# Start-up of the projection phase: the first two row tiles projected in plain fp32, with new staging for weights, x and adjacency chunks

A Trainium2 kernel in raw Bass, reviewed for correctness before it was run.

## The reference

~~~python
import numpy as np
import jax
import jax.numpy as jnp
def _softmax(x, axis=-1):
    return jax.nn.softmax(x, axis=axis)
def _gelu(x):
    return jax.nn.gelu(x, approximate=True)
def _silu(x):
    return jax.nn.silu(x)
def _sigmoid(x):
    return jax.nn.sigmoid(x)
def _layernorm(x, axis=-1, eps=1e-5):
    m = jnp.mean(x, axis=axis, keepdims=True)
    v = jnp.var(x, axis=axis, keepdims=True)
    return (x - m) / jnp.sqrt(v + eps)
def _scatter_add(tgt, idx, src, axis=0):
    return tgt.at[idx].add(src)
def _segment_sum(src, seg, n):
    return jax.ops.segment_sum(src, seg, n)
kernel_name = 'mk_adj_resnorm_d1_adj_512_8852c8'
def setup_inputs(seed: int = 0):
    np.random.seed(seed)
    _w = jnp.asarray
    def _rec_inputs():
        import jax
        import jax.numpy as jnp
        _gk = jax.random.key(seed)
        x = -0.000929 + 1 * jax.random.normal(jax.random.fold_in(_gk, 1), (8, 2048, 512), jnp.float32)
        _a = jax.random.bernoulli(jax.random.fold_in(_gk, 2), 0.0078125, (2048, 2048))
        adj = _a.astype(jnp.int32)
        return x, adj
    x, adj = _rec_inputs()
    def _L0_gnn_setup():
        import jax, jax.numpy as jnp
        import numpy as np
        B, K, DIN, DOUT = (32, 64, 512, 512)
        key = jax.random.key(seed)
        k1, k2, k3, k4 = jax.random.split(key, 4)
        x = jax.random.normal(k1, (B, K, DIN), dtype=jnp.float32)
        adj = jax.random.randint(k2, (K, K), 0, 2, dtype=jnp.int32)
        W = jax.random.normal(k3, (DOUT, 2 * DIN), dtype=jnp.float32) * 0.02
        b = jax.random.normal(k4, (DOUT,), dtype=jnp.float32) * 0.02
        return {'x': x, 'adj': adj, 'W': W, 'b': b}
    _L0_gnn_all = _L0_gnn_setup()
    _L0_gnn_in = {k: v for k, v in _L0_gnn_all.items() if k in ('W', 'b', )}
    del _L0_gnn_all
    return {
        "x": x,
        "adj": adj,
        "L0_gnn_W": _L0_gnn_in["W"],
        "L0_gnn_b": _L0_gnn_in["b"],
    }
def reference(x, adj, L0_gnn_W, L0_gnn_b):
    import jax
    import jax.numpy as jnp
    def _L0_gnn_ref(x, adj, W, b):
        import jax, jax.numpy as jnp
        import numpy as np
        B, K, DIN, DOUT = (32, 64, 512, 512)
        Din = x.shape[-1]
        Wi, Wj = (W[:, :Din], W[:, Din:])
        mi = jnp.einsum('bkd,od->bko', x, Wi)
        mj = jnp.einsum('bkd,od->bko', x, Wj)
        a = adj.astype(x.dtype)
        deg = a.sum(axis=1)
        out = deg[None, :, None] * (mi + b) + jnp.einsum('ij,bjo->bio', a, mj)
        return out
    x = _layernorm(x + _L0_gnn_ref(x, adj, L0_gnn_W, L0_gnn_b), axis=-1)
    return x
_drawn_inputs = setup_inputs
def setup_inputs(seed=0):
    import zlib
    import numpy as np
    out = dict(_drawn_inputs(seed))
    spreads = {}
    factors = {}
    for name, (base, spread) in spreads.items():
        noise = np.random.default_rng([zlib.crc32(name.encode()), seed]).standard_normal(out[name].shape)
        drawn = base * np.exp(spread * noise) if base else spread * noise
        out[name] = jnp.asarray(drawn.astype(out[name].dtype))
    for name, factor in factors.items():
        out[name] = (out[name] * factor).astype(out[name].dtype)
    return out
~~~

## The kernel before

This version passed the check below.

~~~python
import concourse.bass as bass
from concourse import mybir
from contextlib import ExitStack
def bass_adj_resnorm(nc, x, xt, adjt, wt, b, out):
    fp32 = mybir.dt.float32
    fp32r = mybir.dt.float32r
    bf16 = mybir.dt.bfloat16
    i32 = mybir.dt.int32
    u32 = mybir.dt.uint32
    i8 = mybir.dt.int8
    ALU = mybir.AluOpType
    ACT = mybir.ActivationFunctionType
    AX = mybir.AxisListType
    NB, N, D = x.shape
    DO = wt.shape[2]
    P = 128
    NT = N // P
    DK = D // P
    IB = N // DO
    TPB = DO // P
    GT = 4
    AB = 4
    NG = NT // GT
    NP = NT // 2
    TILES = NB * NT
    WARM_UP = 48
    LN = 7
    EPS = 1e-5
    HI_BITS = 0xFFFFF000
    S = 4096.0
    x_tiles = x.rearrange("b (t p) d -> (b t) p d", p=P)
    out_tiles = out.rearrange("b (t p) d -> (b t) p d", p=P)
    ctx = ExitStack()
    with ctx:
        def sb(name, shape, dt):
            return ctx.enter_context(nc.sbuf_tensor(name, shape, dt))
        def pb(name):
            return ctx.enter_context(nc.psum_tensor(name, [P, 512], fp32))
        def sem(name):
            return ctx.enter_context(nc.semaphore(name))
        mi_dram = nc.dram_tensor("mi_dram", [TILES, P, DO], fp32, kind="Internal").ap()
        adjT8 = sb("adjT8", [P, NT, N], i8)
        adjT = [sb(f"adjT{s}", [P, NT, P], fp32r) for s in range(2)]
        mj_hi = sb("mj_hi", [P, NT, DO], fp32r)
        mj_lo = sb("mj_lo", [P, NT, DO], fp32r)
        W_hi = sb("W_hi", [P, 2 * DK, DO], fp32r)
        W_lo = sb("W_lo", [P, 2 * DK, DO], fp32r)
        W_df = sb("W_df", [P, 2 * DK, DO], fp32r)
        x_raw = [sb(f"x_raw{s}", [P, D], fp32) for s in range(2)]
        x_top = sb("x_top", [P, D], fp32)
        x_hi = [sb(f"x_hi{s}", [P, D], fp32r) for s in range(2)]
        x_lo = [sb(f"x_lo{s}", [P, D], fp32r) for s in range(2)]
        x_df = [sb(f"x_df{s}", [P, D], fp32r) for s in range(2)]
        cross = [sb(f"cross{h}", [P, DO], fp32) for h in range(2)]
        mj = sb("mj", [P, DO], fp32)
        mi = sb("mi", [P, DO], fp32)
        mi_in = [sb(f"mi_in{s}", [P, DO], fp32) for s in range(2)]
        r = [sb(f"r{s}", [P, D], fp32) for s in range(GT)]
        adj_in = [sb(f"adj_in{s}", [P, DO], i32) for s in range(AB)]
        deg_part = sb("deg_part", [P, DO], fp32)
        bias = sb("bias", [P, DO], fp32)
        deg = sb("deg", [P, NT], fp32)
        ones = sb("ones", [P, 2], fp32)
        warm = sb("warm", [P, P], bf16)
        stats = sb("stats", [P, 6], fp32)
        mean_var = sb("mean_var", [P, 2], fp32)
        var_eps = sb("var_eps", [P, 1], fp32)
        std = sb("std", [P, 1], fp32)
        inv0 = sb("inv0", [P, 1], fp32)
        newton = sb("newton", [P, 2], fp32)
        inv_std = sb("inv_std", [P, 1], fp32)
        main_ps = [pb(f"main_ps{h}") for h in range(2)]
        cross_ps = [pb(f"cross_ps{h}") for h in range(2)]
        agg_ps = [pb(f"agg_ps{s}") for s in range(2)]
        deg_ps = pb("deg_ps")
        w_stage = [r[0], r[1], r[2], r[3], mi_in[0], mi_in[1], deg_part, mi]
        w_top = [mj, cross[1]]
        w_loaded = [sem(f"w_loaded{c}") for c in range(2 * DK)]
        w_top_ready = sem("w_top_ready")
        w_hi_ready = sem("w_hi_ready")
        w_lo_ready = sem("w_lo_ready")
        w_ready = sem("w_ready")
        b_loaded = sem("b_loaded")
        x_loaded = [sem(f"x_loaded{s}") for s in range(2)]
        x_top_ready = sem("x_top_ready")
        x_rest_ready = sem("x_rest_ready")
        x_parts_ready = sem("x_parts_ready")
        x_df_ready = sem("x_df_ready")
        cross_done = sem("cross_done")
        cross_ready = sem("cross_ready")
        main_done = sem("main_done")
        mj_ready = sem("mj_ready")
        mj_hi_ready = sem("mj_hi_ready")
        mj_lo_ready = sem("mj_lo_ready")
        mi_ready = sem("mi_ready")
        mi_stored = sem("mi_stored")
        mi_loaded = [sem(f"mi_loaded{s}") for s in range(2)]
        r_loaded = [sem(f"r_loaded{s}") for s in range(GT)]
        adj_loaded = [sem(f"adj_loaded{s}") for s in range(AB)]
        adj_cast = sem("adj_cast")
        deg_part_ready = sem("deg_part_ready")
        deg_in_psum = sem("deg_in_psum")
        deg_ready = sem("deg_ready")
        adjT_ready = sem("adjT_ready")
        zeroed = sem("zeroed")
        mib_ready = sem("mib_ready")
        res_ready = sem("res_ready")
        agg_done = sem("agg_done")
        sum_ready = sem("sum_ready")
        ln_step = sem("ln_step")
        std_ready = sem("std_ready")
        norm_ready = sem("norm_ready")
        out_stored = [sem(f"out_stored{s}") for s in range(GT)]
        block = ctx.enter_context(nc.Block())
        CHUNKS = IB * NT
        PROJ_CHUNKS = 2
        AGG_CHUNKS = [0, 3, 3, 3, 3, 2, 2, 4, 4, 4, 4, 0, 0, 0, 0, 0]
        def agg_chunks(i):
            first = PROJ_CHUNKS * NT + sum(AGG_CHUNKS[:i])
            return range(first, first + AGG_CHUNKS[i])
        def over_batches(eng, batch):
            batch(0)
            with eng.Fori(1, NB - 1) as bt:
                batch(bt)
            batch(NB - 1)
        def over_groups(eng, zero, final, group):
            if zero:
                for g in range(NG):
                    group(g)
            elif final:
                with eng.Fori(0, NG - 1) as g:
                    group(g)
                group(NG - 1)
            else:
                with eng.Fori(0, NG) as g:
                    group(g)
        def known(*v):
            return all(isinstance(a, int) for a in v)
        @block.sync
        def _(sp):
            def load_chunk(c):
                if c >= AB:
                    sp.wait_ge(adj_cast, c - AB + 1)
                    sp.wait_ge(deg_part_ready, c - AB + 1)
                sp.dma_start(adj_in[c % AB][:, :], adjt[c // NT, c % NT]).then_inc(adj_loaded[c % AB], 16)
            sp.dma_start(x_raw[0][:, :], xt[0]).then_inc(x_loaded[0], 16)
            for c in range(DK, 2 * DK):
                sp.dma_start(w_stage[c][:, :], wt[c]).then_inc(w_loaded[c], 16)
            sp.dma_start(x_raw[1][:, :], xt[1]).then_inc(x_loaded[1], 16)
            for c in range(DK):
                sp.dma_start(w_stage[c][:, :], wt[c]).then_inc(w_loaded[c], 16)
            sp.dma_start(bias[:, :], b.partition_broadcast(P)).then_inc(b_loaded, 16)
            for c in range(AB):
                load_chunk(c)
            def load_mi(m, u):
                sp.dma_start(mi_in[u % 2][:, :], mi_dram[m]).then_inc(mi_loaded[u % 2], 16)
            def load_r(m, u):
                sp.dma_start(r[u][:, :], x_tiles[m]).then_inc(r_loaded[u], 16)
            def batch(bt):
                zero = known(bt) and bt == 0
                base = NT * bt
                def proj(g):
                    for u in range(GT):
                        n = base + GT * g + u
                        if zero:
                            for c in range(PROJ_CHUNKS * (GT * g + u), PROJ_CHUNKS * (GT * g + u + 1)):
                                load_chunk(c + AB)
                        sp.wait_ge(mi_ready, n + 1)
                        sp.dma_start(mi_dram[n], mi[:, :]).then_inc(mi_stored, 16)
                over_groups(sp, zero, False, proj)
                sp.wait_ge(mi_stored, 16 * (base + 2))
                for u in range(2):
                    load_mi(base + u, u)
                for u in range(GT - 1):
                    if not zero:
                        sp.wait_ge(out_stored[u], 16 * NG * bt)
                    load_r(base + u, u)
                def agg(g):
                    for u in range(GT):
                        i = GT * g + u
                        m = base + i
                        begin = known(g) and g == 0
                        ending = known(g) and g == NG - 1
                        if begin and u == 0:
                            sp.wait_ge(mi_stored, 16 * (base + NT))
                        if not (ending and u >= GT - 2):
                            sp.wait_ge(res_ready, m + 1)
                            load_mi(m + 2, u)
                        if not (ending and u >= 1):
                            if not (zero and begin and u == 0):
                                sp.wait_ge(out_stored[(u + 3) % GT], 16 * (NG * bt + g + (u + 3) // GT))
                            load_r(m + 3, (u + 3) % GT)
                        if zero:
                            for c in agg_chunks(i):
                                if c + AB < CHUNKS:
                                    load_chunk(c + AB)
                        sp.wait_ge(norm_ready, m + 1)
                        sp.dma_start(out_tiles[m], r[u][:, :]).then_inc(out_stored[u], 16)
                agg(0)
                if zero:
                    for g in range(1, NG - 1):
                        agg(g)
                else:
                    with sp.Fori(1, NG - 1) as g:
                        agg(g)
                agg(NG - 1)
            over_batches(sp, batch)
            for u in range(GT):
                sp.wait_ge(out_stored[u], 16 * NG * NB)
        @block.gpsimd
        def _(pool):
            pool.memset(warm[:, :], 0.0).then_inc(zeroed, 1)
            pool.memset(ones[:, :], 1.0).then_inc(zeroed, 1)
            def difference(n, s):
                pool.wait_ge(x_parts_ready, 2 * n + 2)
                pool.tensor_tensor(x_df[s][:, :], x_top[:, :], x_lo[s][:, :].bitcast(fp32),
                                   ALU.subtract).then_inc(x_df_ready, 1)
            def rest_of_mj(n, t):
                pool.wait_ge(mj_hi_ready, n + 1)
                pool.tensor_tensor(mj_lo[:, bass.ds(t, 1), :].rearrange("p t d -> p (t d)"), mj[:, :],
                                   mj_hi[:, bass.ds(t, 1), :].rearrange("p t d -> p (t d)").bitcast(fp32),
                                   ALU.subtract).then_inc(mj_lo_ready, 1)
            def add_bias(m, u, turn):
                pool.wait_ge(mi_loaded[u % 2], turn)
                pool.tensor_tensor(mi_in[u % 2][:, :], mi_in[u % 2][:, :], bias[:, :], ALU.add).then_inc(mib_ready, 1)
            difference(0, 0)
            def batch(bt):
                zero = known(bt) and bt == 0
                final = known(bt) and bt == NB - 1
                def proj(g):
                    for u in range(GT):
                        n = NT * bt + GT * g + u
                        if not (final and known(g) and g == NG - 1 and u == GT - 1):
                            difference(n + 1, (u + 1) % 2)
                        rest_of_mj(n, GT * g + u)
                over_groups(pool, zero, final, proj)
                if zero:
                    pool.wait_ge(b_loaded, 16)
                with pool.Fori(0, NP) as k:
                    for u in range(2):
                        add_bias(NT * bt + 2 * k + u, u, 16 * (NP * bt + k + 1))
            over_batches(pool, batch)
        @block.tensor
        def _(pe):
            def project(n, s, h, first):
                half = 1 - h
                if first and h == 0:
                    pe.wait_ge(w_ready, DK)
                if first and h == 1:
                    pe.wait_ge(w_ready, 2 * DK)
                if h == 0:
                    pe.wait_ge(x_df_ready, n + 1)
                if not first:
                    pe.wait_ge(cross_ready, 2 * n - 1 + h)
                for k in range(DK):
                    last = nc.tensor.matmul(cross_ps[h][:, :], x_df[s][:, k * P:(k + 1) * P],
                                            W_df[:, half * DK + k, :], start=(k == 0), stop=(k == DK - 1))
                last.then_inc(cross_done, 1)
                if first and h == 0:
                    pe.wait_ge(w_hi_ready, DK)
                if first and h == 1:
                    pe.wait_ge(w_hi_ready, 2 * DK)
                if not first:
                    pe.wait_ge(mj_ready if h == 0 else mi_ready, n)
                for k in range(DK):
                    nc.tensor.matmul(main_ps[h][:, :], x_hi[s][:, k * P:(k + 1) * P],
                                     W_hi[:, half * DK + k, :], start=(k == 0), stop=False)
                    last = nc.tensor.matmul(main_ps[h][:, :], x_lo[s][:, k * P:(k + 1) * P],
                                            W_lo[:, half * DK + k, :], start=False, stop=(k == DK - 1))
                last.then_inc(main_done, 1)
            def degrees(q):
                pe.wait_ge(deg_part_ready, NT * (q + 1))
                for t in range(TPB):
                    last = nc.tensor.matmul(deg_ps[:, 2 * t:2 * t + 2], deg_part[:, t * P:(t + 1) * P], ones[:, :],
                                            start=True, stop=True)
                last.then_inc(deg_in_psum, 1)
            def aggregate(bt, i, s, first, wait_free):
                m = NT * bt + i
                if wait_free:
                    pe.wait_ge(sum_ready, m - 1)
                pe.wait_ge(adjT_ready, m + 1)
                if first:
                    pe.wait_ge(mj_lo_ready, NT * bt + NT - 1)
                for j in range(NT):
                    if first and j == NT - 1:
                        pe.wait_ge(mj_lo_ready, NT * bt + NT)
                    for part in (mj_hi, mj_lo):
                        last = nc.tensor.matmul(agg_ps[s][:, :], adjT[s][:, j, :], part[:, j, :],
                                                start=(j == 0 and part is mj_hi),
                                                stop=(j == NT - 1 and part is mj_lo))
                last.then_inc(agg_done, 1)
            def batch(bt):
                zero = known(bt) and bt == 0
                final = known(bt) and bt == NB - 1
                def proj(g):
                    for u in range(GT):
                        n = NT * bt + GT * g + u
                        for h in range(2):
                            project(n, u % 2, h, zero and known(g) and g == 0 and u == 0)
                            if zero and g == 2 and u == 0 and h == 0:
                                degrees(0)
                over_groups(pe, zero, False, proj)
                if zero:
                    for i in range(NT):
                        if i == 1:
                            degrees(1)
                        if i == 7:
                            degrees(2)
                        if i == 11:
                            degrees(3)
                        aggregate(0, i, i % 2, i == 0, i >= 2)
                else:
                    for i in range(2):
                        aggregate(bt, i, i, i == 0, True)
                    with pe.Fori(1, NP) as k:
                        for i in range(2):
                            aggregate(bt, 2 * k + i, i, False, True)
            pe.wait_ge(zeroed, 2)
            with pe.Fori(0, WARM_UP // 4) as _:
                for _ in range(4):
                    nc.tensor.matmul(agg_ps[0][:, 0:P], warm[:, :], warm[:, :], start=True, stop=True)
            over_batches(pe, batch)
        @block.scalar
        def _(act):
            def copy_w_hi(c, order):
                act.wait_ge(w_top_ready, order + 1)
                nc.scalar.activation(W_hi[:, c, :], w_top[order % 2][:, :], ACT.Copy).then_inc(w_hi_ready, 1)
            def parts(n, s):
                act.wait_ge(x_top_ready, n + 1)
                if not (known(n) and n < 2):
                    act.wait_ge(main_done, 2 * n - 2)
                nc.scalar.activation(x_hi[s][:, :], x_top[:, :], ACT.Copy).then_inc(x_parts_ready, 1)
                act.wait_ge(x_rest_ready, n + 1)
                nc.scalar.activation(x_lo[s][:, :], x_raw[s][:, :], ACT.Copy, scale=S).then_inc(x_parts_ready, 1)
            def load_x(n, s):
                act.wait_ge(x_parts_ready, 2 * n - 2)
                act.dma_start(x_raw[s][:, :], xt[n]).then_inc(x_loaded[s], 16)
            def take_cross(n, h):
                act.wait_ge(cross_done, 2 * n + 1 + h)
                if not (known(n) and n == 0):
                    act.wait_ge(mj_ready if h == 0 else mi_ready, n)
                elif h == 1:
                    act.wait_ge(w_ready, 2 * DK)
                    act.wait_ge(w_hi_ready, 2 * DK)
                nc.scalar.activation(cross[h][:, :], cross_ps[h][:, :], ACT.Copy).then_inc(cross_ready, 1)
            def top_of_mj(n, t):
                act.wait_ge(mj_ready, n + 1)
                nc.scalar.activation(mj_hi[:, bass.ds(t, 1), :].rearrange("p t d -> p (t d)"), mj[:, :],
                                     ACT.Copy).then_inc(mj_hi_ready, 1)
            def cast_chunk(c):
                s = c % AB
                act.wait_ge(adj_loaded[s], 16 * (c // AB + 1))
                q, j = c // NT, c % NT
                nc.scalar.activation(adjT8[:, j, q * DO:(q + 1) * DO], adj_in[s][:, :], ACT.Copy).then_inc(adj_cast, 1)
            def widen(i, s, chunks):
                if chunks is not None:
                    act.wait_ge(adj_cast, chunks)
                nc.scalar.activation(adjT[s][:, :, :], adjT8[:, :, bass.ds(i * P, P)], ACT.Copy).then_inc(adjT_ready, 1)
            def root(m):
                act.wait_ge(ln_step, LN * m + 3)
                nc.scalar.activation(std[:, :], var_eps[:, :], ACT.Sqrt).then_inc(std_ready, 1)
            for order in range(DK):
                copy_w_hi(DK + order, order)
            parts(0, 0)
            load_x(2, 0)
            for order in range(DK):
                copy_w_hi(order, DK + order)
            def batch(bt):
                zero = known(bt) and bt == 0
                final = known(bt) and bt == NB - 1
                def proj(g):
                    last_group = known(g) and g == NG - 1
                    for u in range(GT):
                        t = GT * g + u
                        n = NT * bt + t
                        if not (final and last_group and u == GT - 1):
                            parts(n + 1, (u + 1) % 2)
                        take_cross(n, 0)
                        if not (final and last_group and u >= GT - 3):
                            load_x(n + 3, (u + 1) % 2)
                        if zero:
                            cast_chunk(PROJ_CHUNKS * t)
                        take_cross(n, 1)
                        top_of_mj(n, t)
                        if zero:
                            cast_chunk(PROJ_CHUNKS * t + 1)
                        if last_group and u in (0, 2):
                            widen(u // 2, u // 2, NT if zero else None)
                over_groups(act, zero, True, proj)
                if zero:
                    for i in range(NT):
                        for c in agg_chunks(i):
                            cast_chunk(c)
                        if i < NT - 2:
                            act.wait_ge(agg_done, i + 1)
                            widen(i + 2, i % 2, NT * ((i + 2) // TPB + 1))
                        root(i)
                else:
                    with act.Fori(0, NP - 1) as k:
                        for i in range(2):
                            m = NT * bt + 2 * k + i
                            act.wait_ge(agg_done, m + 1)
                            widen(2 * k + i + 2, i, None)
                            root(m)
                    for i in range(2):
                        root(NT * bt + NT - 2 + i)
            over_batches(act, batch)
        @block.vector
        def _(dve):
            def split_w(c, order):
                top = w_top[order % 2]
                dve.wait_ge(w_loaded[c], 16)
                if order >= 2:
                    dve.wait_ge(w_hi_ready, order - 1)
                    dve.wait_ge(w_ready, order - 1)
                nc.vector.tensor_scalar(top[:, :].bitcast(u32), w_stage[c][:, :].bitcast(u32),
                                        HI_BITS, None, ALU.bitwise_and).then_inc(w_top_ready, 1)
                dve.wait_ge(w_top_ready, order + 1)
                nc.vector.tensor_tensor(W_lo[:, c, :], w_stage[c][:, :], top[:, :], ALU.subtract).then_inc(w_lo_ready, 1)
                dve.wait_ge(w_lo_ready, order + 1)
                nc.vector.scalar_tensor_tensor(W_df[:, c, :], top[:, :], 1.0 / S, W_lo[:, c, :].bitcast(fp32),
                                               ALU.mult, ALU.subtract).then_inc(w_ready, 1)
            def split_x(n, s, turn):
                dve.wait_ge(x_loaded[s], turn)
                if not (known(n) and n == 0):
                    dve.wait_ge(x_parts_ready, 2 * n)
                    dve.wait_ge(x_df_ready, n)
                nc.vector.tensor_scalar(x_top[:, :].bitcast(u32), x_raw[s][:, :].bitcast(u32),
                                        HI_BITS, None, ALU.bitwise_and).then_inc(x_top_ready, 1)
                dve.wait_ge(x_top_ready, n + 1)
                nc.vector.tensor_tensor(x_raw[s][:, :], x_raw[s][:, :], x_top[:, :],
                                        ALU.subtract).then_inc(x_rest_ready, 1)
            def combine_mj(n):
                dve.wait_ge(main_done, 2 * n + 1)
                dve.wait_ge(cross_ready, 2 * n + 1)
                if not (known(n) and n == 0):
                    dve.wait_ge(mj_lo_ready, n)
                else:
                    dve.wait_ge(w_hi_ready, 2 * DK)
                nc.vector.scalar_tensor_tensor(mj[:, :], main_ps[0][:, :], 1.0 + 1.0 / S, cross[0][:, :],
                                               ALU.mult, ALU.subtract).then_inc(mj_ready, 1)
            def combine_mi(n):
                dve.wait_ge(main_done, 2 * n + 2)
                dve.wait_ge(cross_ready, 2 * n + 2)
                if not (known(n) and n == 0):
                    dve.wait_ge(mi_stored, 16 * n)
                nc.vector.scalar_tensor_tensor(mi[:, :], main_ps[1][:, :], 1.0 + 1.0 / S, cross[1][:, :],
                                               ALU.mult, ALU.subtract).then_inc(mi_ready, 1)
            def count_chunk(c):
                s = c % AB
                dve.wait_ge(adj_loaded[s], 16 * (c // AB + 1))
                if c == 0:
                    dve.wait_ge(w_ready, 2 * DK)
                if c % NT == 0:
                    if c:
                        dve.wait_ge(deg_in_psum, c // NT)
                    nc.vector.tensor_copy(deg_part[:, :], adj_in[s][:, :]).then_inc(deg_part_ready, 1)
                else:
                    dve.wait_ge(deg_part_ready, c)
                    nc.vector.tensor_tensor(deg_part[:, :], deg_part[:, :], adj_in[s][:, :],
                                            ALU.add).then_inc(deg_part_ready, 1)
            def take_degrees(q):
                dve.wait_ge(deg_in_psum, q + 1)
                nc.vector.tensor_copy(deg[:, q * TPB:(q + 1) * TPB],
                                      deg_ps[:, 0:2 * TPB].rearrange("p (t c) -> p t c", c=2)[:, :, 0]
                                      ).then_inc(deg_ready, 1)
            def residual(m, i, u, turn):
                dve.wait_ge(mib_ready, m + 1)
                dve.wait_ge(r_loaded[u], turn)
                if known(m) and m < NT:
                    dve.wait_ge(deg_ready, m // TPB + 1)
                nc.vector.scalar_tensor_tensor(r[u][:, :], mi_in[u % 2][:, :], deg[:, bass.ds(i, 1)], r[u][:, :],
                                               ALU.mult, ALU.add).then_inc(res_ready, 1)
            def normalise(m, u, s):
                dve.wait_ge(res_ready, m + 1)
                dve.wait_ge(agg_done, m + 1)
                nc.vector.tensor_tensor(r[u][:, :], agg_ps[s][:, :], r[u][:, :], ALU.add).then_inc(sum_ready, 1)
                dve.drain()
                nc.vector.bn_stats(stats[:, :], r[u][:, :]).then_inc(ln_step, 1)
                dve.drain()
                nc.vector.bn_aggr(mean_var[:, :], stats[:, :]).then_inc(ln_step, 1)
                dve.wait_ge(ln_step, LN * m + 2)
                nc.vector.tensor_scalar_add(var_eps[:, :], mean_var[:, 1:2], EPS).then_inc(ln_step, 1)
                dve.wait_ge(std_ready, m + 1)
                nc.vector.reciprocal(inv0[:, :], std[:, :]).then_inc(ln_step, 1)
                dve.wait_ge(ln_step, LN * m + 4)
                nc.vector.scalar_tensor_tensor(newton[:, 0:1], inv0[:, :], var_eps[:, :], inv0[:, :],
                                               ALU.mult, ALU.mult).then_inc(ln_step, 1)
                dve.wait_ge(ln_step, LN * m + 5)
                nc.vector.tensor_scalar(newton[:, 1:2], newton[:, 0:1], -0.5, 1.5,
                                        ALU.mult, ALU.add).then_inc(ln_step, 1)
                dve.wait_ge(ln_step, LN * m + 6)
                nc.vector.tensor_tensor(inv_std[:, :], inv0[:, :], newton[:, 1:2], ALU.mult).then_inc(ln_step, 1)
                dve.wait_ge(ln_step, LN * m + 7)
                nc.vector.tensor_scalar(r[u][:, :], r[u][:, :], mean_var[:, 0:1], inv_std[:, :],
                                        ALU.subtract, ALU.mult).then_inc(norm_ready, 1)
            split_w(DK, 0)
            split_x(0, 0, 16)
            for order in range(1, DK):
                split_w(DK + order, order)
            for order in range(DK):
                split_w(order, DK + order)
            split_x(1, 1, 16)
            def batch(bt):
                zero = known(bt) and bt == 0
                final = known(bt) and bt == NB - 1
                def proj(g):
                    for u in range(GT):
                        t = GT * g + u
                        n = NT * bt + t
                        combine_mj(n)
                        if not (final and known(g) and g == NG - 1 and u >= GT - 2):
                            split_x(n + 2, u % 2, 16 * (NP * bt + 2 * g + u // 2 + 2))
                        if zero:
                            count_chunk(PROJ_CHUNKS * t)
                        combine_mi(n)
                        if zero:
                            count_chunk(PROJ_CHUNKS * t + 1)
                        if zero and g == 3 and u == 1:
                            take_degrees(0)
                over_groups(dve, zero, final, proj)
                base = NT * bt
                residual(base, 0, 0, 16 * (NG * bt + 1))
                def agg(g):
                    for u in range(GT):
                        i = GT * g + u
                        m = base + i
                        if zero:
                            for c in agg_chunks(i):
                                count_chunk(c)
                            if i == 2:
                                take_degrees(1)
                            if i == 7:
                                take_degrees(2)
                            if i == 11:
                                take_degrees(3)
                        ending = known(g) and g == NG - 1 and u == GT - 1
                        if not ending:
                            residual(m + 1, i + 1, (u + 1) % GT, 16 * (NG * bt + g + 1 + (u + 1) // GT))
                        normalise(m, u, u % 2)
                if zero:
                    for g in range(NG):
                        agg(g)
                else:
                    with dve.Fori(0, NG - 1) as g:
                        agg(g)
                    agg(NG - 1)
            over_batches(dve, batch)
def kernel(**inputs):
    import numpy as _np
    import concourse.bacc as _bacc
    from concourse import mybir as _mybir
    from concourse.bass_utils import run_bass_kernel_spmd as _run
    x = _np.asarray(inputs["x"])
    adj = _np.asarray(inputs["adj"])
    w = _np.asarray(inputs["L0_gnn_W"])
    nb, n, d = x.shape
    do = w.shape[0]
    p = 128
    laid = {
        "x": x,
        "xt": x.reshape(nb * n // p, p, d // p, p).transpose(0, 3, 2, 1).reshape(nb * n // p, p, d),
        "adjt": adj.reshape(n // do, do, n // p, p).transpose(0, 2, 3, 1),
        "wt": w.reshape(do, 2 * d // p, p).transpose(1, 2, 0),
        "b": _np.asarray(inputs["L0_gnn_b"]),
    }
    nc = _bacc.Bacc("TRN2", target_bir_lowering=False, num_devices=1, dynamic_dma_scratch_size=4096)
    arrays, args = {}, []
    for name in ("x", "xt", "adjt", "wt", "b"):
        a = _np.ascontiguousarray(laid[name])
        arrays[f"in_{name}"] = a
        args.append(nc.dram_tensor(f"in_{name}", a.shape, _mybir.dt.from_np(a.dtype), kind="ExternalInput").ap())
    args.append(nc.dram_tensor("out_0", x.shape, _mybir.dt.float32, kind="ExternalOutput").ap())
    bass_adj_resnorm(nc, *args)
    r = _run(nc, [arrays], core_ids=[0])
    return r.results[0]["out_0"]
~~~

## The change

The start of the kernel is bound by splitting the weights into fp32r parts before the TensorEngine may run its first projection. This version projects row tiles 0 and 1 directly from the staged fp32 weights and fp32 x, so useful matmuls begin as soon as the loads land and the warm-up can shrink from 48 to 28. Meanwhile VectorE and ScalarE split the weights, each slice getting its own scratch in the half of `adjT8` that is not filled until aggregation. The adjacency chunks that tiles 0 and 1 would have handled move to tiles 2 to 5, and the semaphore counts of the split path are rebased by `NATIVE`.

~~~diff
--- before.py
+++ after.py
@@ -22,9 +22,10 @@
     AB = 4
     NG = NT // GT
     NP = NT // 2
     TILES = NB * NT
-    WARM_UP = 48
+    WARM_UP = 28
+    NATIVE = 2
     LN = 7
     EPS = 1e-5
     HI_BITS = 0xFFFFF000
     S = 4096.0
@@ -73,14 +74,19 @@
         cross_ps = [pb(f"cross_ps{h}") for h in range(2)]
         agg_ps = [pb(f"agg_ps{s}") for s in range(2)]
         deg_ps = pb("deg_ps")
         w_stage = [r[0], r[1], r[2], r[3], mi_in[0], mi_in[1], deg_part, mi]
-        w_top = [mj, cross[1]]
+        scratch = [adjT8[:, 2 * q:2 * q + 2, N // 2:N].bitcast(fp32) for q in range(NT // 2)]
+        w_top = scratch
+        x_first = [adj_in[2][:, :].bitcast(fp32), adj_in[3][:, :].bitcast(fp32)]
+        def halves(ap):
+            return ap.rearrange("p (a d) -> p a d", a=2)
         w_loaded = [sem(f"w_loaded{c}") for c in range(2 * DK)]
         w_top_ready = sem("w_top_ready")
         w_hi_ready = sem("w_hi_ready")
         w_lo_ready = sem("w_lo_ready")
         w_ready = sem("w_ready")
+        x_first_loaded = [sem(f"x_first_loaded{s}") for s in range(NATIVE)]
         b_loaded = sem("b_loaded")
         x_loaded = [sem(f"x_loaded{s}") for s in range(2)]
         x_top_ready = sem("x_top_ready")
         x_rest_ready = sem("x_rest_ready")
@@ -112,12 +118,15 @@
         norm_ready = sem("norm_ready")
         out_stored = [sem(f"out_stored{s}") for s in range(GT)]
         block = ctx.enter_context(nc.Block())
         CHUNKS = IB * NT
-        PROJ_CHUNKS = 2
+        PROJ_CHUNKS = [0, 0, 3, 3, 3, 3, 2, 2, 2, 2, 2, 2, 2, 2, 2, 2]
         AGG_CHUNKS = [0, 3, 3, 3, 3, 2, 2, 4, 4, 4, 4, 0, 0, 0, 0, 0]
+        def proj_chunks(t):
+            first = sum(PROJ_CHUNKS[:t])
+            return range(first, first + PROJ_CHUNKS[t])
         def agg_chunks(i):
-            first = PROJ_CHUNKS * NT + sum(AGG_CHUNKS[:i])
+            first = sum(PROJ_CHUNKS) + sum(AGG_CHUNKS[:i])
             return range(first, first + AGG_CHUNKS[i])
         def over_batches(eng, batch):
             batch(0)
             with eng.Fori(1, NB - 1) as bt:
@@ -142,17 +151,26 @@
                 if c >= AB:
                     sp.wait_ge(adj_cast, c - AB + 1)
                     sp.wait_ge(deg_part_ready, c - AB + 1)
                 sp.dma_start(adj_in[c % AB][:, :], adjt[c // NT, c % NT]).then_inc(adj_loaded[c % AB], 16)
-            sp.dma_start(x_raw[0][:, :], xt[0]).then_inc(x_loaded[0], 16)
+            def store_mi(n):
+                sp.wait_ge(mi_ready, n + 1)
+                sp.dma_start(mi_dram[n], mi[:, :]).then_inc(mi_stored, 16)
+            sp.dma_start(x_first[0], xt[0]).then_inc(x_first_loaded[0], 16)
             for c in range(DK, 2 * DK):
                 sp.dma_start(w_stage[c][:, :], wt[c]).then_inc(w_loaded[c], 16)
-            sp.dma_start(x_raw[1][:, :], xt[1]).then_inc(x_loaded[1], 16)
+            sp.dma_start(x_first[1], xt[1]).then_inc(x_first_loaded[1], 16)
             for c in range(DK):
                 sp.dma_start(w_stage[c][:, :], wt[c]).then_inc(w_loaded[c], 16)
+            for s in range(2):
+                sp.dma_start(x_raw[s][:, :], xt[NATIVE + s]).then_inc(x_loaded[s], 16)
             sp.dma_start(bias[:, :], b.partition_broadcast(P)).then_inc(b_loaded, 16)
-            for c in range(AB):
+            for c in range(2):
                 load_chunk(c)
+            for n in range(NATIVE):
+                sp.wait_ge(main_done, NATIVE + n + 1)
+                load_chunk(2 + n)
+                store_mi(n)
             def load_mi(m, u):
                 sp.dma_start(mi_in[u % 2][:, :], mi_dram[m]).then_inc(mi_loaded[u % 2], 16)
             def load_r(m, u):
                 sp.dma_start(r[u][:, :], x_tiles[m]).then_inc(r_loaded[u], 16)
@@ -160,14 +178,14 @@
                 zero = known(bt) and bt == 0
                 base = NT * bt
                 def proj(g):
                     for u in range(GT):
-                        n = base + GT * g + u
+                        if zero and GT * g + u < NATIVE:
+                            continue
                         if zero:
-                            for c in range(PROJ_CHUNKS * (GT * g + u), PROJ_CHUNKS * (GT * g + u + 1)):
+                            for c in proj_chunks(GT * g + u):
                                 load_chunk(c + AB)
-                        sp.wait_ge(mi_ready, n + 1)
-                        sp.dma_start(mi_dram[n], mi[:, :]).then_inc(mi_stored, 16)
+                        store_mi(base + GT * g + u)
                 over_groups(sp, zero, False, proj)
                 sp.wait_ge(mi_stored, 16 * (base + 2))
                 for u in range(2):
                     load_mi(base + u, u)
@@ -211,9 +229,9 @@
         def _(pool):
             pool.memset(warm[:, :], 0.0).then_inc(zeroed, 1)
             pool.memset(ones[:, :], 1.0).then_inc(zeroed, 1)
             def difference(n, s):
-                pool.wait_ge(x_parts_ready, 2 * n + 2)
+                pool.wait_ge(x_parts_ready, 2 * (n - NATIVE) + 2)
                 pool.tensor_tensor(x_df[s][:, :], x_top[:, :], x_lo[s][:, :].bitcast(fp32),
                                    ALU.subtract).then_inc(x_df_ready, 1)
             def rest_of_mj(n, t):
                 pool.wait_ge(mj_hi_ready, n + 1)
@@ -222,14 +240,16 @@
                                    ALU.subtract).then_inc(mj_lo_ready, 1)
             def add_bias(m, u, turn):
                 pool.wait_ge(mi_loaded[u % 2], turn)
                 pool.tensor_tensor(mi_in[u % 2][:, :], mi_in[u % 2][:, :], bias[:, :], ALU.add).then_inc(mib_ready, 1)
-            difference(0, 0)
+            difference(NATIVE, 0)
             def batch(bt):
                 zero = known(bt) and bt == 0
                 final = known(bt) and bt == NB - 1
                 def proj(g):
                     for u in range(GT):
+                        if zero and GT * g + u < NATIVE:
+                            continue
                         n = NT * bt + GT * g + u
                         if not (final and known(g) and g == NG - 1 and u == GT - 1):
                             difference(n + 1, (u + 1) % 2)
                         rest_of_mj(n, GT * g + u)
@@ -241,28 +261,37 @@
                         add_bias(NT * bt + 2 * k + u, u, 16 * (NP * bt + k + 1))
             over_batches(pool, batch)
         @block.tensor
         def _(pe):
+            def project_native(n, h):
+                into = main_ps[h] if n == 0 else cross_ps[h]
+                if h == 0:
+                    pe.wait_ge(x_first_loaded[n], 16)
+                for k in range(DK):
+                    c = (1 - h) * DK + k
+                    if n == 0:
+                        pe.wait_ge(w_loaded[c], 16)
+                    last = nc.tensor.matmul(into[:, :], x_first[n][:, k * P:(k + 1) * P], w_stage[c][:, :],
+                                            start=(k == 0), stop=(k == DK - 1))
+                last.then_inc(main_done, 1)
             def project(n, s, h, first):
                 half = 1 - h
-                if first and h == 0:
-                    pe.wait_ge(w_ready, DK)
-                if first and h == 1:
-                    pe.wait_ge(w_ready, 2 * DK)
+                if first:
+                    pe.wait_ge(w_ready, (h + 1) * DK)
                 if h == 0:
-                    pe.wait_ge(x_df_ready, n + 1)
-                if not first:
-                    pe.wait_ge(cross_ready, 2 * n - 1 + h)
+                    pe.wait_ge(x_df_ready, n - NATIVE + 1)
+                if first:
+                    pe.wait_ge(mj_ready if h == 0 else mi_ready, NATIVE)
+                else:
+                    pe.wait_ge(cross_ready, 2 * (n - NATIVE) - 1 + h)
                 for k in range(DK):
                     last = nc.tensor.matmul(cross_ps[h][:, :], x_df[s][:, k * P:(k + 1) * P],
                                             W_df[:, half * DK + k, :], start=(k == 0), stop=(k == DK - 1))
                 last.then_inc(cross_done, 1)
-                if first and h == 0:
-                    pe.wait_ge(w_hi_ready, DK)
-                if first and h == 1:
-                    pe.wait_ge(w_hi_ready, 2 * DK)
-                if not first:
-                    pe.wait_ge(mj_ready if h == 0 else mi_ready, n)
+                if first:
+                    pe.wait_ge(w_hi_ready, (h + 1) * DK)
+                    pe.wait_ge(w_lo_ready, (h + 1) * DK)
+                pe.wait_ge(mj_ready if h == 0 else mi_ready, n)
                 for k in range(DK):
                     nc.tensor.matmul(main_ps[h][:, :], x_hi[s][:, k * P:(k + 1) * P],
                                      W_hi[:, half * DK + k, :], start=(k == 0), stop=False)
                     last = nc.tensor.matmul(main_ps[h][:, :], x_lo[s][:, k * P:(k + 1) * P],
@@ -279,12 +308,12 @@
                 if wait_free:
                     pe.wait_ge(sum_ready, m - 1)
                 pe.wait_ge(adjT_ready, m + 1)
                 if first:
-                    pe.wait_ge(mj_lo_ready, NT * bt + NT - 1)
+                    pe.wait_ge(mj_lo_ready, NT * bt + NT - 1 - NATIVE)
                 for j in range(NT):
                     if first and j == NT - 1:
-                        pe.wait_ge(mj_lo_ready, NT * bt + NT)
+                        pe.wait_ge(mj_lo_ready, NT * bt + NT - NATIVE)
                     for part in (mj_hi, mj_lo):
                         last = nc.tensor.matmul(agg_ps[s][:, :], adjT[s][:, j, :], part[:, j, :],
                                                 start=(j == 0 and part is mj_hi),
                                                 stop=(j == NT - 1 and part is mj_lo))
@@ -293,11 +322,13 @@
                 zero = known(bt) and bt == 0
                 final = known(bt) and bt == NB - 1
                 def proj(g):
                     for u in range(GT):
+                        if zero and GT * g + u < NATIVE:
+                            continue
                         n = NT * bt + GT * g + u
                         for h in range(2):
-                            project(n, u % 2, h, zero and known(g) and g == 0 and u == 0)
+                            project(n, u % 2, h, zero and GT * g + u == NATIVE)
                             if zero and g == 2 and u == 0 and h == 0:
                                 degrees(0)
                 over_groups(pe, zero, False, proj)
                 if zero:
@@ -318,31 +349,40 @@
             pe.wait_ge(zeroed, 2)
             with pe.Fori(0, WARM_UP // 4) as _:
                 for _ in range(4):
                     nc.tensor.matmul(agg_ps[0][:, 0:P], warm[:, :], warm[:, :], start=True, stop=True)
+            for h in range(2):
+                for n in range(NATIVE):
+                    project_native(n, h)
             over_batches(pe, batch)
         @block.scalar
         def _(act):
             def copy_w_hi(c, order):
                 act.wait_ge(w_top_ready, order + 1)
-                nc.scalar.activation(W_hi[:, c, :], w_top[order % 2][:, :], ACT.Copy).then_inc(w_hi_ready, 1)
+                nc.scalar.activation(halves(W_hi[:, c, :]), w_top[order], ACT.Copy).then_inc(w_hi_ready, 1)
+            def native_mj_hi(n):
+                act.wait_ge(main_done, n + 1)
+                nc.scalar.activation(mj_hi[:, n, :], (main_ps if n == 0 else cross_ps)[0][:, :],
+                                     ACT.Copy).then_inc(mj_hi_ready, 1)
+            def native_mi(n):
+                act.wait_ge(main_done, NATIVE + n + 1)
+                if n:
+                    act.wait_ge(mi_stored, 16 * n)
+                nc.scalar.activation(mi[:, :], (main_ps if n == 0 else cross_ps)[1][:, :],
+                                     ACT.Copy).then_inc(mi_ready, 1)
             def parts(n, s):
-                act.wait_ge(x_top_ready, n + 1)
-                if not (known(n) and n < 2):
+                act.wait_ge(x_top_ready, n - NATIVE + 1)
+                if not (known(n) and n < NATIVE + 2):
                     act.wait_ge(main_done, 2 * n - 2)
                 nc.scalar.activation(x_hi[s][:, :], x_top[:, :], ACT.Copy).then_inc(x_parts_ready, 1)
-                act.wait_ge(x_rest_ready, n + 1)
+                act.wait_ge(x_rest_ready, n - NATIVE + 1)
                 nc.scalar.activation(x_lo[s][:, :], x_raw[s][:, :], ACT.Copy, scale=S).then_inc(x_parts_ready, 1)
             def load_x(n, s):
-                act.wait_ge(x_parts_ready, 2 * n - 2)
+                act.wait_ge(x_parts_ready, 2 * (n - NATIVE) - 2)
                 act.dma_start(x_raw[s][:, :], xt[n]).then_inc(x_loaded[s], 16)
             def take_cross(n, h):
-                act.wait_ge(cross_done, 2 * n + 1 + h)
-                if not (known(n) and n == 0):
-                    act.wait_ge(mj_ready if h == 0 else mi_ready, n)
-                elif h == 1:
-                    act.wait_ge(w_ready, 2 * DK)
-                    act.wait_ge(w_hi_ready, 2 * DK)
+                act.wait_ge(cross_done, 2 * (n - NATIVE) + 1 + h)
+                act.wait_ge(mj_ready if h == 0 else mi_ready, n)
                 nc.scalar.activation(cross[h][:, :], cross_ps[h][:, :], ACT.Copy).then_inc(cross_ready, 1)
             def top_of_mj(n, t):
                 act.wait_ge(mj_ready, n + 1)
                 nc.scalar.activation(mj_hi[:, bass.ds(t, 1), :].rearrange("p t d -> p (t d)"), mj[:, :],
@@ -360,31 +400,39 @@
                 act.wait_ge(ln_step, LN * m + 3)
                 nc.scalar.activation(std[:, :], var_eps[:, :], ACT.Sqrt).then_inc(std_ready, 1)
             for order in range(DK):
                 copy_w_hi(DK + order, order)
-            parts(0, 0)
-            load_x(2, 0)
-            for order in range(DK):
+            native_mj_hi(0)
+            copy_w_hi(0, DK)
+            native_mj_hi(1)
+            parts(NATIVE, 0)
+            load_x(NATIVE + 2, 0)
+            native_mi(0)
+            for order in range(1, DK):
                 copy_w_hi(order, DK + order)
+            native_mi(1)
             def batch(bt):
                 zero = known(bt) and bt == 0
                 final = known(bt) and bt == NB - 1
                 def proj(g):
                     last_group = known(g) and g == NG - 1
                     for u in range(GT):
                         t = GT * g + u
                         n = NT * bt + t
+                        if zero and t < NATIVE:
+                            continue
                         if not (final and last_group and u == GT - 1):
                             parts(n + 1, (u + 1) % 2)
                         take_cross(n, 0)
                         if not (final and last_group and u >= GT - 3):
                             load_x(n + 3, (u + 1) % 2)
                         if zero:
-                            cast_chunk(PROJ_CHUNKS * t)
+                            for c in proj_chunks(t)[:-1]:
+                                cast_chunk(c)
                         take_cross(n, 1)
                         top_of_mj(n, t)
                         if zero:
-                            cast_chunk(PROJ_CHUNKS * t + 1)
+                            cast_chunk(proj_chunks(t)[-1])
                         if last_group and u in (0, 2):
                             widen(u // 2, u // 2, NT if zero else None)
                 over_groups(act, zero, True, proj)
                 if zero:
@@ -407,51 +455,52 @@
             over_batches(act, batch)
         @block.vector
         def _(dve):
             def split_w(c, order):
-                top = w_top[order % 2]
+                top = w_top[order]
                 dve.wait_ge(w_loaded[c], 16)
-                if order >= 2:
-                    dve.wait_ge(w_hi_ready, order - 1)
-                    dve.wait_ge(w_ready, order - 1)
-                nc.vector.tensor_scalar(top[:, :].bitcast(u32), w_stage[c][:, :].bitcast(u32),
+                nc.vector.tensor_scalar(top.bitcast(u32), halves(w_stage[c][:, :]).bitcast(u32),
                                         HI_BITS, None, ALU.bitwise_and).then_inc(w_top_ready, 1)
                 dve.wait_ge(w_top_ready, order + 1)
-                nc.vector.tensor_tensor(W_lo[:, c, :], w_stage[c][:, :], top[:, :], ALU.subtract).then_inc(w_lo_ready, 1)
+                nc.vector.tensor_tensor(halves(W_lo[:, c, :]), halves(w_stage[c][:, :]), top,
+                                        ALU.subtract).then_inc(w_lo_ready, 1)
                 dve.wait_ge(w_lo_ready, order + 1)
-                nc.vector.scalar_tensor_tensor(W_df[:, c, :], top[:, :], 1.0 / S, W_lo[:, c, :].bitcast(fp32),
+                nc.vector.scalar_tensor_tensor(halves(W_df[:, c, :]), top, 1.0 / S,
+                                               halves(W_lo[:, c, :]).bitcast(fp32),
                                                ALU.mult, ALU.subtract).then_inc(w_ready, 1)
+            def native_mj_lo(n):
+                dve.wait_ge(main_done, n + 1)
+                dve.wait_ge(mj_hi_ready, n + 1)
+                nc.vector.tensor_tensor(mj_lo[:, n, :], (main_ps if n == 0 else cross_ps)[0][:, :],
+                                        mj_hi[:, n, :].bitcast(fp32), ALU.subtract).then_inc(mj_ready, 1)
             def split_x(n, s, turn):
                 dve.wait_ge(x_loaded[s], turn)
-                if not (known(n) and n == 0):
-                    dve.wait_ge(x_parts_ready, 2 * n)
-                    dve.wait_ge(x_df_ready, n)
+                if not (known(n) and n == NATIVE):
+                    dve.wait_ge(x_parts_ready, 2 * (n - NATIVE))
+                    dve.wait_ge(x_df_ready, n - NATIVE)
                 nc.vector.tensor_scalar(x_top[:, :].bitcast(u32), x_raw[s][:, :].bitcast(u32),
                                         HI_BITS, None, ALU.bitwise_and).then_inc(x_top_ready, 1)
-                dve.wait_ge(x_top_ready, n + 1)
+                dve.wait_ge(x_top_ready, n - NATIVE + 1)
                 nc.vector.tensor_tensor(x_raw[s][:, :], x_raw[s][:, :], x_top[:, :],
                                         ALU.subtract).then_inc(x_rest_ready, 1)
             def combine_mj(n):
                 dve.wait_ge(main_done, 2 * n + 1)
-                dve.wait_ge(cross_ready, 2 * n + 1)
-                if not (known(n) and n == 0):
-                    dve.wait_ge(mj_lo_ready, n)
-                else:
-                    dve.wait_ge(w_hi_ready, 2 * DK)
+                dve.wait_ge(cross_ready, 2 * (n - NATIVE) + 1)
+                if not (known(n) and n == NATIVE):
+                    dve.wait_ge(mj_lo_ready, n - NATIVE)
                 nc.vector.scalar_tensor_tensor(mj[:, :], main_ps[0][:, :], 1.0 + 1.0 / S, cross[0][:, :],
                                                ALU.mult, ALU.subtract).then_inc(mj_ready, 1)
             def combine_mi(n):
                 dve.wait_ge(main_done, 2 * n + 2)
-                dve.wait_ge(cross_ready, 2 * n + 2)
-                if not (known(n) and n == 0):
-                    dve.wait_ge(mi_stored, 16 * n)
+                dve.wait_ge(cross_ready, 2 * (n - NATIVE) + 2)
+                dve.wait_ge(mi_stored, 16 * n)
                 nc.vector.scalar_tensor_tensor(mi[:, :], main_ps[1][:, :], 1.0 + 1.0 / S, cross[1][:, :],
                                                ALU.mult, ALU.subtract).then_inc(mi_ready, 1)
             def count_chunk(c):
                 s = c % AB
                 dve.wait_ge(adj_loaded[s], 16 * (c // AB + 1))
                 if c == 0:
-                    dve.wait_ge(w_ready, 2 * DK)
+                    dve.wait_ge(main_done, NATIVE)
                 if c % NT == 0:
                     if c:
                         dve.wait_ge(deg_in_psum, c // NT)
                     nc.vector.tensor_copy(deg_part[:, :], adj_in[s][:, :]).then_inc(deg_part_ready, 1)
@@ -493,30 +542,35 @@
                 nc.vector.tensor_tensor(inv_std[:, :], inv0[:, :], newton[:, 1:2], ALU.mult).then_inc(ln_step, 1)
                 dve.wait_ge(ln_step, LN * m + 7)
                 nc.vector.tensor_scalar(r[u][:, :], r[u][:, :], mean_var[:, 0:1], inv_std[:, :],
                                         ALU.subtract, ALU.mult).then_inc(norm_ready, 1)
-            split_w(DK, 0)
-            split_x(0, 0, 16)
+            for order in range(DK):
+                split_w(DK + order, order)
+            native_mj_lo(0)
+            split_w(0, DK)
+            native_mj_lo(1)
+            split_x(NATIVE, 0, 16)
             for order in range(1, DK):
-                split_w(DK + order, order)
-            for order in range(DK):
                 split_w(order, DK + order)
-            split_x(1, 1, 16)
+            split_x(NATIVE + 1, 1, 16)
             def batch(bt):
                 zero = known(bt) and bt == 0
                 final = known(bt) and bt == NB - 1
                 def proj(g):
                     for u in range(GT):
                         t = GT * g + u
                         n = NT * bt + t
+                        if zero and t < NATIVE:
+                            continue
                         combine_mj(n)
                         if not (final and known(g) and g == NG - 1 and u >= GT - 2):
-                            split_x(n + 2, u % 2, 16 * (NP * bt + 2 * g + u // 2 + 2))
+                            split_x(n + 2, u % 2, 16 * (NP * bt + 2 * g + u // 2 + 1))
                         if zero:
-                            count_chunk(PROJ_CHUNKS * t)
+                            for c in proj_chunks(t)[:-1]:
+                                count_chunk(c)
                         combine_mi(n)
                         if zero:
-                            count_chunk(PROJ_CHUNKS * t + 1)
+                            count_chunk(proj_chunks(t)[-1])
                         if zero and g == 3 and u == 1:
                             take_degrees(0)
                 over_groups(dve, zero, final, proj)
                 base = NT * bt
~~~

## The check

The check is the build for the chip, then a run in the instruction-level simulator with its race detector on. The run must end, and the outputs must be finite and agree with the reference within bounds. The ways it can end:

A. it passes
B. a data race: two accesses to the same memory (SBUF, PSUM or DRAM) that nothing orders, a PSUM bank conflict among them
C. a semaphore race: a wait that different increments can meet, or an increment or clear that is not ordered with a wait and can change what the wait sees
D. deadlock or hang: instructions wait on each other for ever, whether the build finds the cycle, the simulator stops, or the run times out
E. NaN or inf turns up in an output or on the way
F. wrong values: finite, but they differ from the reference by more than the check allows
G. a read of memory that was never written or still holds another tile's data, or an access out of bounds
H. the build refuses the kernel: no space, an operand or instruction that the hardware rules do not allow, or a check of the builder such as low-precision accumulation
I. the chip stops the program with an error

## The review, before the run

The constants are NT=16, DK=4, GT=4, AB=4, NB=8 and NATIVE=2.

**Rebased semaphores.** These are the first risk.
- `main_done`, `mj_ready`, `mi_ready` and `mj_hi_ready` stay absolute. The native code gives 4, 2, 2 and 2 increments. `project(2, 0)` brings `main_done` to 5, which is the 2n+1 that `combine_mj(2)` waits for.
- `x_top_ready`, `x_rest_ready`, `x_parts_ready`, `x_df_ready`, `cross_done`, `cross_ready` and `mj_lo_ready` start at tile 2, and every wait on them subtracts NATIVE. `aggregate` waits for 16bt+14, which is the count after the last rest of the batch.
- `x_loaded`: tile n+2 is load number 8bt+2g+u//2+1 of its slot, matching the changed turn. Tiles 2 and 3 come from SP, tile 4 from the ScalarE prologue and the rest from `load_x(n + 3, ...)`.
- `mi_ready` has two writers. VectorE's first increment follows `dve.wait_ge(mi_stored, 16 * n)` at 32, after both ScalarE increments, so no wait is ambiguous.

**Memory in two roles.**
- `x_first` lies in `adj_in[2]` and `adj_in[3]`. PE order is (n0,h0), (n1,h0), (n0,h1), (n1,h1). SP's `main_done` waits at 3 and 4 are therefore exactly the last reads of x tiles 0 and 1.
- `mi` is `w_stage[7]`. `native_mi(0)` waits for `main_done` 3, after both PE reads. The VectorE read in `split_w(7, 3)` is covered too. ScalarE has passed `copy_w_hi(0, DK)`, which needs `w_top_ready` 5, and VectorE reaches that increment only after waiting for `w_lo_ready` 4.
- `deg_part` is `w_stage[6]`. `count_chunk(0)` waits for `main_done` 2, and VectorE's own reads come earlier. `r` and `mi_in` are reloaded only after SP has seen `mi_ready` 16.
- `w_top` uses columns 1024 to 2047 of `adjT8`. The projection chunks sum to 12+20=32, so they fill q=0 and 1 only. Chunk 32 is cast in aggregation, long after PE waited for `w_ready` 8. Each slice has its own scratch, so dropping the reuse waits is sound.
- `mi` between stores: `native_mi(1)` waits for `mi_stored` 16 and `combine_mi(2)` for 32.

**PSUM.** Native results occupy four banks: `main_ps[0]`, `cross_ps[0]`, `main_ps[1]` and `cross_ps[1]`. VectorE reads the mj banks after ScalarE through `mj_hi_ready`. `project(2, h)` overwrites them only after `mj_ready` or `mi_ready` reaches 2. Each bank holds one accumulation group of 512 fp32 columns. `native_mj_lo` takes only one PSUM input, which is the limit the Trainium skill's PSUM page gives for VectorE.

**Order and deadlock.**
- In the prologue, VectorE's `native_mj_lo(0)` needs ScalarE's copy after four `w_top_ready` increments already given. `copy_w_hi(0, DK)` then needs VectorE's next split, which does not wait on it. Native PE work waits only on the warm-up's `zeroed` and on loads. SP issues the x, weight and bias loads before its first wait.
- With three chunks per tile, SP refills c+4 before `store_mi(t)`. At t=3 the load behind chunk 5 waits for VectorE's `combine_mi(3)`, which needs `store_mi(2)`, already issued. Chunks 10 and 11, needed at t=5, are loaded at t=4.
- Chunk 15 is counted at t=7, before `degrees(0)` at t=8. Chunk 16 is still counted at t=8, behind `deg_in_psum` 1. The aggregation chunks still start at 32 and end at 64.

**Shapes and numerics.** `x_first[n][:, k * P:(k + 1) * P]` is the same lhsT layout as before, and c=(1-h)*4+k picks Wj for mj. Native mj gets the same fp32r top and remainder as `top_of_mj` and `rest_of_mj`. Its fp32 sum needs no cross term.

**Least trusted place.** `adjT8[:, 2 * q:2 * q + 2, N // 2:N].bitcast(fp32)` changes the element size from 1 to 4 bytes on a strided slice. The bytes work out: 1024 become 256 elements, the 2048-byte row step becomes 512 elements, and the 1024-byte offset is aligned. The shape [128, 2, 256] matches `halves(...)`. The earlier version used only same-size bitcasts, so builder support is assumed, not shown.

Chances: A 88%, B 3%, C 1%, D 2%, E 0.5%, F 1.5%, G 1%, H 2.5%, I 0.5%.

Forecast: A.

## The result

The version passed the check. It also gave the right result on a Trainium2 chip.

## Which parts matter

Each of these was run through the same check:

- the change without its part at lines 297 to 368 (from `n = NT * bt + GT * g + u`) of the kernel before: was refused by the build ("ValueError: I-1199: sem-ge-imm wait on semaphore #120 (x_df_ready) compares with -1, which the hardware reads as unsigned 4294967295. A wait value must be between 0 and 2147483647. /   line 613, in kernel: r = _run(nc, [arrays], core_ids=[0])")

## Why

The version passed in the simulator with the race detector on, and gave the right result on a Trainium2 chip. One run with a part left out is shown. The other orderings below come from reading the code.

**Rebased counts and skipped trips belong together.** The split path now starts at tile 2, so its semaphores count from there. `pe.wait_ge(x_df_ready, n - NATIVE + 1)` gives 1 at n=2, but -1 at n=0.

The run without lines 297 to 368 put back the TensorEngine loop that starts at tile 0, along with the old ScalarE start-up and its old waits, and took out the calls of `project_native`. The rebased `project` stayed, and the build refused it: "sem-ge-imm wait on semaphore #120 (x_df_ready) compares with -1". In the full change, the TensorEngine skips tiles 0 and 1 by `if zero and GT * g + u < NATIVE:` followed by `continue`.

The new `first` flag is needed for the same reason. At n=2, h=0 the else branch `pe.wait_ge(cross_ready, 2 * (n - NATIVE) - 1 + h)` would also ask for -1. The flag replaces that wait with `mj_ready` at 2. Keeping the flag on tile 0 with the skip in place would leave that value (not run).

**`x_first` inside `adj_in[2]` and `adj_in[3]`.** The native loop runs h outside and n inside, so `main_done` counts (n0,h0), (n1,h0), (n0,h1), (n1,h1). SP waits with `sp.wait_ge(main_done, NATIVE + n + 1)`, which is 3 and 4, the last reads of x tiles 0 and 1. With the two loops swapped, `main_done` 2 would no longer mean that tile 1's mj is finished, and `native_mj_hi(1)` could read its bank too early (not run).

**PSUM banks of the native results.** ScalarE reads the mj bank first, and VectorE follows after `dve.wait_ge(mj_hi_ready, n + 1)`. `project(2, 0)` overwrites `cross_ps[0]` only after `mj_ready` 2, and `project(2, 1)` overwrites `cross_ps[1]` only after `mi_ready` 2. Both `main_ps` banks have the wait `pe.wait_ge(mj_ready if h == 0 else mi_ready, n)`. For h=0, `x_df_ready` 1 already comes behind `split_x(NATIVE, 0)`, which VectorE issues after `native_mj_lo(1)`. For h=1, dropping the `first` wait would leave nothing to keep the cross matmuls of `project(2, 1)` from overwriting `cross_ps[1]` before `native_mi(1)` has read it (not run).

**Staging that is used again.** `deg_part` is `w_stage[6]`. TensorE's last read of it is in the second native group, and `count_chunk(0)` waits for `main_done` 2. `mi` is `w_stage[7]`, and `native_mi(0)` waits for 3. VectorE's own read of that slice is covered as well: ScalarE has passed `copy_w_hi(0, DK)`, whose `w_top_ready` 5 VectorE gives only after waiting for `w_lo_ready` 4.

**Scratch in `adjT8`.** Eight separate slices occupy columns 1024 to 2047, so the old waits on reuse could go. `PROJ_CHUNKS` sums to 32, so projection casts write only columns 0 to 1023. Chunk 32 is cast in aggregation trip i=1, after `agg_done` 1. That in turn follows TensorE's wait for `w_ready` 8.

**Chunks.** Chunk 15 falls in trip t=7, before `degrees(0)` in trip t=8. Chunk 16 comes after it, behind `deg_in_psum` 1. `proj_chunks(t)[-1]` is never taken from an empty range, because t=0 and t=1 are skipped.

**Not settled.** The partial run was stopped at build, so it says nothing about the data orderings. No run removes a single wait, so which waits are strictly necessary is not shown. Any gain in time is not shown either.

## On a chip

The result states that this version also gave the right result on a Trainium2 chip; the number of chip runs is not shown. The Trainium skill's PSUM page says that two engines meeting in one bank and quadrant can read wrong data near the edge of the overlap window without an error. By the code, the waits on `main_done`, `mj_hi_ready`, `mj_ready` and `mi_ready` keep the native banks apart whatever the timing.

## The review in hindsight

The forecast was right. The deciding steps were two counts. The order of the four native matmul groups was set against the `main_done` waits of 2 to 4, and the absolute semaphores were kept apart from those that start at tile 2. The bitcast named as least trusted was accepted by the build.

There is one real gap. The review says "every wait on them subtracts NATIVE" but does not evaluate those waits at the smallest n that reaches them. That is where the only partial run failed: `n - NATIVE + 1` is -1 at n=0. The `cross_ready` formula is -1 at n=2, h=0, and only `first` avoids it. The skip lines and the `first` argument, `zero and GT * g + u == NATIVE`, close this suspicion, and the review should have quoted them.

## What to carry to other kernels

When a change rebases semaphore counts by a constant, evaluate every changed wait at the lowest index that reaches it, and check that each engine skips the trips below. The run shown here was refused at build for a wait value of -1, so in this kernel the skip and the rebase have to arrive together. When new work joins an existing counter, write out the order of its increments and match each wait to the event it is meant to follow.
